# A change to a kernel

A Trainium2 kernel in raw Bass. Each change is traced through the code before it is run; then its result is given, and at the end why.

## The inputs

The reference program's inputs, by name, type and shape:

~~~text
x: float32 [8, 1024, 256]
adj: float32 [8, 1024, 1024]
L0_gnn_W_q: float32 [256, 256]
L0_gnn_b_q: float32 [256]
L0_gnn_W_k: float32 [256, 256]
L0_gnn_b_k: float32 [256]
L0_gnn_W_v: float32 [256, 256]
L0_gnn_b_v: float32 [256]
L0_gnn_w_g: float32 [512]
L0_gnn_b_g: float32 []
L1_gnn_fc_w: float32 [256, 256]
L1_gnn_fc_b: float32 [256]
L1_gnn_q_w: float32 [1, 256]
L1_gnn_q_b: float32 [1]
L1_gnn_k_w: float32 [1, 256]
L1_gnn_k_b: float32 [1]
L2_gnn_Wq: float32 [256, 256]
L2_gnn_bq: float32 [256]
L2_gnn_Wk: float32 [256, 256]
L2_gnn_bk: float32 [256]
L2_gnn_Wv: float32 [256, 256]
L2_gnn_bv: float32 [256]
L2_gnn_Wo: float32 [256, 256]
L2_gnn_bo: float32 [256]
L2_gnn_g1: float32 [256]
L2_gnn_b1: float32 [256]
L2_gnn_g2: float32 [256]
L2_gnn_b2: float32 [256]
L2_gnn_Wf1: float32 [256, 1024]
L2_gnn_bf1: float32 [1024]
L2_gnn_Wf2: float32 [1024, 256]
L2_gnn_bf2: float32 [256]
L3_gnn_Wq: float32 [256, 256]
L3_gnn_bq: float32 [256]
L3_gnn_Wk: float32 [256, 256]
L3_gnn_bk: float32 [256]
L3_gnn_Wv: float32 [256, 256]
L3_gnn_bv: float32 [256]
L3_gnn_Wo: float32 [256, 256]
L3_gnn_bo: float32 [256]
L3_gnn_gamma: float32 [256]
L3_gnn_beta: float32 [256]
~~~

## The kernel

This version passes the check below. Parts that the changes do not touch are left out, as marked.

~~~python
from contextlib import ExitStack
import concourse.bass as bass
from concourse import mybir
P = 128
B, N, D = 8, 1024, 256
H = 8
HD = D // H
F = 4 * D
NT = N // P
DC = D // P
FC = F // P
HG = 4
UNITS = H * NT
GROUPS = UNITS // 8
PAIRS = GROUPS // 2
HALF = 512
LAG = 3
PROBS = 4
SCALE = float(HD) ** -0.5
LN_EPS = 1e-5
# ... lines 21 to 30 left out
STACK = [0, 2, 3]
LAST_STEP = 8 * (GROUPS - 1) + 22
class Ring:
    def __init__(self, banks):
        self.banks, self.index, self.owner, self.nth, self.count = banks, {}, [], [], {"act": 0, "dve": 0, "lo": 0}
        self.lo_done, self.hi_done, self.slots = {}, {}, []
    def add(self, key, owner, split=False):
        self.index[key] = len(self.owner)
        self.owner.append(owner)
        self.count[owner] += 1
        if split:
            self.lo_done[key] = len(self.lo_done) + 1
            if owner == "act":
                self.slots.append(key)
            else:
                self.hi_done[key] = self.count[owner]
        self.nth.append(self.lo_done[key] if owner == "lo" else self.count[owner])
# ... lines 48 to 55 left out
def turn_ring():
    ring = Ring(3)
    def attention(a):
        for s in range(LAST_STEP + 1):
            u = s - LAG
            if 0 <= u < UNITS:
                ring.add((a, "P", u, 0), "act")
                ring.add((a, "P", u, 1), "dve")
            if s >= 20 and (s - 20) % 8 == 0:
                ring.add((a, "O", (s - 20) // 8), "dve")
            if a and s >= 29 and (s - 29) % 16 == 0:
                ring.add((a, "T", (s - 29) // 16), "act")
            if a and s >= 30 and (s - 30) % 16 == 0:
                ring.add((a, "W", (s - 30) // 16), "dve")
    attention(0)
    for t in range(NT):
        ring.add(("gat", t, 0), "act")
        ring.add(("gat", t, 1), "dve")
# ... lines 74 to 86 stand in the diff
def first_ring():
    ring = Ring(4)
    projections(ring, 0)
# ... lines 90 to 109 stand in the diff
    return ring
COLS = {}
_at = 0
for _name, _n in (("bq0", DC), ("bk0", DC), ("bq1", DC), ("bk1", DC), ("bq2", DC), ("bk2", DC), ("g1", DC),
# ... lines 114 to 116 left out
    COLS[_name] = _at
    _at += _n
NCOLS = _at
def graph_layers(nc, t):
    ctx = ExitStack()
    def sb(name, shape, dt=F32):
        return ctx.enter_context(nc.sbuf_tensor(name, shape, dt))
    def sem(name):
        return ctx.enter_context(nc.semaphore(name))
    ident = sb("ident", [P, P])
    vec = sb("vec", [P, NCOLS])
    w_qkv = [sb(f"w_qkv{a}", [P, 3, 2, DC, D], F16) for a in range(3)]
    w_o = [None] + [sb(f"w_o{a}", [P, DC, D]) for a in (1, 2)]
    w_fc = sb("w_fc", [P, 2, DC, D], F16)
    w_up = sb("w_up", [P, 2, DC, F], F16)
    w_down = sb("w_down", [P, 2, FC, D], F16)
    rows = sb("rows", [P, 11, D])
    R_BV, R_BO, R_BF2, R_GAMMA, R_BETA, R_WGA, R_FCB, R_QW = (0, 1, 2), (None, 3, 4), 5, 6, 7, 8, 9, 10
    wide_wg = sb("wide_wg", [P, 2, DC, P], F16)
    wide_kw = sb("wide_kw", [P, DC, P])
    x_sb = sb("x_sb", [P, NT, D])
    ring_adj = sb("ring_adj", [P, 4, N])
# ... lines 139 to 142 left out
    v_sb = sb("v_sb", [P, NT, D])
    col_row = sb("col_row", [P, N])
# ... lines 145 to 150 left out
    xT = flat[:, 0:DC * N].bitcast(F16).rearrange("p (s c n) -> p s c n", s=2, c=DC)
    x_next = ring_adj[:, 0:2, :].rearrange("p s (t d) -> p (s t) d", d=D)
    normed = flat[:, 2048:4096].rearrange("p (t d) -> p t d", t=NT)
    wide_slots = flat[:, 4096:6144].rearrange("p (i n) -> p i n", i=4)
    parts = flat[:, 6144:10240].bitcast(F16).rearrange("p (w s g n) -> p w s g n", w=2, s=2, g=2)
    products = flat[:, 2048:4096].rearrange("p (t d) -> p t d", t=NT)
    featT = flat[:, 10240:12288].rearrange("p (c n) -> p c n", c=DC)
    gat_pt = flat[:, 12288:14336].rearrange("p (b m n) -> p b m n", b=2, m=NT)
    y_sb = flat[:, 14336:16384].rearrange("p (t d) -> p t d", t=NT)
    act_up = flat[:, 8192:16384].bitcast(F16).rearrange("p (s f n) -> p s f n", s=2, f=FC)
# ... lines 161 to 163 left out
    row_add = small[:, 152:160]
    stats = small[:, 160:208].rearrange("p (t s) -> p t s", t=NT)
    mean_var = small[:, 208:224].rearrange("p (t s) -> p t s", t=NT)
    var_eps, rstd = small[:, 224:232], small[:, 232:240]
    low_units = sb("low_units", [P, PROBS])
    bank_sc = ctx.enter_context(nc.psum_tensor("bank_sc", [P, 4, HALF], F32))
    bank_tr = ctx.enter_context(nc.psum_tensor("bank_tr", [P, 3, HALF], F32))
    bank_o = ctx.enter_context(nc.psum_tensor("bank_o", [P, 2 * P], F32))
    def col(name, c=0):
        return vec[:, COLS[name] + c:COLS[name] + c + 1]
# ... lines 174 to 212 left out
        def _(sp):
            for dst, src in loads:
                sp.dma_start(dst, src).then_inc(w_in, 16)
            sp.wait_ge(w_in, 16 * len(loads))
        @block.gpsimd
        def _(pool):
            pool.memset(ident[:, :], 0.0).then_inc(id_zero, 1)
            pool.wait_ge(id_zero, 1)
            pool.affine_select(out=ident[:, :], in_=ident[:, :], compare_op=ALU.not_equal, fill=1.0, base=0,
                               pattern=[[-1, P]], channel_multiplier=1).then_inc(id_ready, 1)
        @block.tensor
        def _(pe):
            pe.wait_ge(id_ready, 1)
            pe.wait_ge(w_in, 16 * len(loads))
            for i in range(len(turned)):
                if i >= 4:
                    pe.wait_ge(w_copied, i - 3)
                for ci in range(DC):
                    for co in range(DC):
                        last = pe.transpose(bank_sc[:, i % 4, (ci * DC + co) * P:(ci * DC + co + 1) * P],
                                            raw[:, i, co, ci * P:(ci + 1) * P], ident[:, :])
                last.then_inc(w_turned, 1)
        @block.scalar
        def _(act):
            act.wait_ge(w_in, 16 * len(loads))
            for _, staged, (hi, _) in straight:
                act.activation(hi, staged, ACT.Copy).then_inc(w_hi, 1)
# ... lines 240 to 268 left out
    turn, dense = turn_ring(), dense_ring()
    parts_out = [sem("q_parts_out"), sem("k_parts_out")]
    x_in, x_res_in = sem("x_in"), sem("x_res_in")
    adj_in = [sem(f"adj_in{i}") for i in range(4)]
    cat_in = [sem(f"cat_in{g}") for g in range(2)]
    y_out = sem("y_out")
# ... lines 275 to 281 stand in the diff
    v_stats, v_normed, v_leaky = sem("v_stats"), sem("v_normed"), sem("v_leaky")
# ... lines 283 to 289 stand in the diff
    late_cat, late_sems = sem("late_cat"), []
    late_sems += [late_cat, x_res_in, y_out]
    X_DONE = [GROUPS, GROUPS + NT, GROUPS + NT + PAIRS, GROUPS + NT + 2 * PAIRS, GROUPS + NT + 3 * PAIRS]
    exps_before = [0, UNITS + NT, 2 * UNITS + NT]
    v_low_before = exps_before
    pvs_before = [0, GROUPS + NT, 2 * GROUPS + NT]
    def unit(u):
        p, g, n, j = u // 16, u // 8 % 2, u // 4 % 2, u % 4
        return p, g, n, HG * g + j, 2 * p + n
    def turned_by(a, group, owner):
# ... lines 300 to 311 stand in the diff
    def x_of(item):
        return t["x"][item].rearrange("o (t p) d -> p (o t) d", p=P)
# ... lines 314 to 320 stand in the diff
                for r, part in enumerate(order):
                    sp.dma_start(cat[32 * r:32 * r + 32, HG * g:HG * g + HG, :],
                                 spill[w, g, part].rearrange("(j d) n -> d j n", j=HG)).then_inc(done[g], 16)
    STACK_DMAS = 8
    def sp_layer0(sp, item, st):
# ... lines 326 to 331 left out
        sp_stack_parts(sp, st.ring, 0, st.stacks, (cat_in[0], late_cat))
    def sp_layer0_end(sp, st):
# ... lines 334 to 366 stand in the diff
            last = pe.matmul(out, lhs(l, c), rhs(r, c), start=(k == 0), stop=(k == len(steps) - 1))
        return last
    def pe_product(pe, ring, key, lhs, rhs, chunks=DC):
        pe_accumulate(pe, pe_bank(pe, ring, key), lhs, rhs, chunks).then_inc(pe_dense, 1)
    def pe_rows_product(pe, ring, key, lhs, rhs, chunks=DC):
        out = pe_bank(pe, ring, key)
# ... lines 373 to 392 stand in the diff
    def act_evacuate(act, ring, key, dst, func=ACT.Copy, **kw):
        act.wait_ge(pe_dense, ring.filled(key))
        act.activation(dst, bank_sc[:, ring.bank(key), :], func, **kw).then_inc(dense_free["act"], 1)
    def act_split(act, ring, key, hi, func=ACT.Copy, **kw):
# ... lines 397 to 403 left out
        act.wait_ge(pe_dense, ring.filled(key))
        act.activation(hi, bank_sc[:, ring.bank(key), :], func, **kw)
        act.activation(wide_slots[:, k % 4, :], bank_sc[:, ring.bank(key), :], func, **kw
                       ).then_inc(dense_free["act"], 1)
# ... lines 408 to 433 stand in the diff
    class Own:
        def __init__(self, dve):
            self.dve, self.n = dve, 0
        def mark(self, ins):
            self.n += 1
            ins.then_inc(v_own, 1)
        def wait(self):
            self.dve.wait_ge(v_own, self.n)
# ... lines 442 to 444 left out
    def dve_split(dve, ring, key, hi, lo):
        if key in ring.hi_done:
            dve.wait_ge(a_hi, ring.hi_done[key])
            whole = bank_sc[:, ring.bank(key), :]
        else:
# ... lines 450 to 466 stand in the diff
        dve.tensor_tensor(v_sb[:, 2 * i:2 * i + 2, :],
# ... lines 468 to 480 stand in the diff
            sp.dma_start(x_next, x_of(slice(0, 1))).then_inc(x_in, 16)
            sp.dma_start(x_sb[:, :, :], x_of(slice(0, 1))).then_inc(x_res_in, 16)
# ... lines 483 to 495 stand in the diff
            act_layer0_start(act, before_loop)
            act_layer0_end(act, before_loop)
        @block.vector
        def _(dve):
            own = Own(dve)
            dve_layer0_start(dve, own, before_loop)
            dve_layer0_end(dve, before_loop)
# ... lines 503 to 507 left out
    with nc.Fori(0, B) as b:
        next_item = bass.ds((b + 1) % B, 1)
        with nc.Block() as block:
# ... lines 511 to 536 left out
            def _(pool):
                def clip(i):
                    tile = ring_adj[:, i % 4, :]
                    pool.wait_ge(adj_in[i % 4], 16 * (i // 4))
                    pool.tensor_scalar(tile, tile, ADJ_MIN, None, ALU.max).then_inc(p_clip, 1)
# ... lines 542 to 548 stand in the diff
                        pool.tensor_scalar(tile, tile, 1.0, -NEG_INF, ALU.subtract, ALU.mult).then_inc(p_bias, 1)
                        return
                    k, gate = i - 2 * NT, col_row[:, :]
# ... lines 552 to 555 left out
                    pool.tensor_scalar(gate, tile, 0.75, 0.25, ALU.mult, ALU.add).then_inc(p_gate, 1)
                    pool.wait_ge(p_gate, 3 * k + 1)
                    pool.tensor_scalar(gate, gate, GATE_MIN, None, ALU.max).then_inc(p_gate, 1)
                    pool.tensor_scalar(tile, tile, 2.0, -1.0, ALU.mult, ALU.add).then_inc(p_gate, 1)
# ... lines 560 to 581 stand in the diff
                    p, g, n, h, tile = unit(u)
                    if a == 0 and u == 8:
# ... lines 584 to 603 left out
                def attention(a, meanwhile=None):
                    for s in range(LAST_STEP + 1):
# ... lines 606 to 640 left out
                        if a and s >= 29 and (s - 29) % 16 == 0:
# ... lines 642 to 646 left out
                            for c in range(DC):
                                for n in range(2):
                                    last = pe.transpose(bank_tr[:, turn.bank(key), (2 * c + n) * P:(2 * c + n + 1) * P],
                                                        o_nat[:, n, c * P:(c + 1) * P], ident[:, :])
                            last.then_inc(pe_turn, 1)
                        if a and s >= 30 and (s - 30) % 16 == 0:
# ... lines 653 to 656 left out
                            for n in range(2):
                                for c in range(DC):
                                    last = pe.matmul(bank_tr[:, turn.bank(key), n * D:(n + 1) * D],
# ... lines 660 to 684 stand in the diff
                        turn_probs(("gat", s), probs[:, s % PROBS, :], s)
                    n = s - 1
                    if n >= 0:
                        for i in range(2):
                            k = turn.index[("gat", n, i)]
                            pe.wait_ge(turn_free[turn.owner[k]], turn.nth[k])
                        if n == 0:
                            pe.wait_ge(dense_free["dve"], dense.nth[dense.index[(1, "feat", 3)]])
                            pe.wait_ge(dense_free["act"], dense.nth[dense.index[(1, "k", 1)]])
# ... lines 694 to 722 stand in the diff
                    tile = ring_adj[:, i % 4, :]
                    if i < NT:
                        if i >= 4:
                            act.wait_ge(adj_in[i % 4], 16 * (i // 4))
# ... lines 727 to 736 left out
                def attention(a, meanwhile=None):
                    first = STACK[a] * NT
                    for s in range(LAST_STEP + 1):
# ... lines 740 to 762 left out
                        if a and s >= 29 and (s - 29) % 16 == 0:
                            pair = (s - 29) // 16
                            if pair >= 1:
# ... lines 766 to 780 stand in the diff
                    if s < NT:
                        if s >= PROBS:
                            act.wait_ge(pe_turn, turn.filled(("gat", s - PROBS, 1)))
                        act.activation(probs[:, s % PROBS, :], col_row[:, :], ACT.Identity,
                                       bias=row_add[:, s:s + 1]).then_inc(a_line, 1)
                    n = s - 1
                    if 0 <= n < NT:
                        act.wait_ge(v_leaky, n + 1)
                        act.activation(probs[:, n % PROBS, :], probs[:, n % PROBS, :], ACT.Exp, scale=-1.0,
                                       bias=low2[:, n:n + 1], accum_out=sums[:, n:n + 1]).then_inc(a_exp, 1)
                    n = s - 2
                    if n >= 0:
# ... lines 793 to 811 stand in the diff
                act_layer0_end(act, in_loop)
            @block.vector
            def _(dve):
                own = Own(dve)
# ... lines 816 to 830 left out
                def finish(a, group):
# ... lines 832 to 839 left out
                    ins = dve.tensor_tensor(
# ... lines 841 to 865 left out
                def attention(a, meanwhile=None):
                    for s in range(LAST_STEP + 1):
                        if s < UNITS:
                            biased(a, s)
                        u = s - LAG
                        if 0 <= u < UNITS:
                            group = u // 8
                            if u % 8 == 0 and group >= 2:
                                dve.wait_ge(pe_pv, pvs_before[a] + group - 1)
# ... lines 875 to 880 stand in the diff
                            finish(a, (s - 20) // 8)
                        if a and s >= 30 and (s - 30) % 16 == 0:
                            project_out(a, (s - 30) // 16)
                def row_stats(tiles):
                    for i in tiles:
                        own.mark(dve.bn_stats(stats[:, i, :], x_sb[:, i, :]))
# ... lines 887 to 919 stand in the diff
                        dve.wait_ge(a_line, s + 1)
                        dve.wait_ge(p_bias, NT + s - 1)
                        dve.tensor_tensor_reduce(buf, buf, ring_adj[:, s % 4, :], -1.0, BIG, ALU.add, ALU.min,
# ... lines 923 to 929 left out
                    if 0 <= n < NT:
                        if n >= 2:
                            dve.wait_ge(pe_pv, GROUPS + n - 1)
                        take_turned(("gat", n, 1), gat_pt[:, n % 2, 4:8, :])
                    n = s - 4
                    if 0 <= n < NT:
# ... lines 936 to 960 stand in the diff
                    dve.tensor_tensor(xs, xs, bank_sc[:, dense.bank(("ffn", "down", i)), :].rearrange(
# ... lines 962 to 973 stand in the diff
    nc.sync.wait_ge(x_res_in, 16)
# ... lines 975 to 997 left out
~~~

## The check

Each version is built for the chip and then run in the instruction-level simulator with its race detector on. The run must end, and the outputs must be finite and agree with the reference within bounds. A version can fail by a data race, a semaphore race, a deadlock, NaN or inf, wrong values, a read of memory that it has not written, or a refusal by the build. The simulator fills memory that was never written with NaN and refuses most reads of bytes that still belong to an earlier tile.

## Change 1, to the kernel above

~~~diff
--- before.py
+++ after.py
@@ -74,13 +74,22 @@
     attention(1)
     attention(2)
     return ring
+QK = [(0, 0, 0), (0, 1, 0), (0, 0, 1), (0, 1, 1), (1, 0, 0), (1, 0, 1), (1, 1, 0), (1, 1, 1)]
+UP = [(f, h) for h in range(2) for f in range(FC)]
 def projections(ring, layer):
-    for i in range(4):
-        ring.add((layer, "xT", i), "act" if layer == 2 else "lo", split=True)
+    def x_half(h):
+        for i in (2 * h, 2 * h + 1):
+            ring.add((layer, "xT", i), "act" if layer == 2 else "lo", split=True)
+    x_half(0)
     if layer == 0:
+        x_half(1)
         for i in range(2):
             ring.add((0, "c", i), "act")
+    if layer == 3:
+        ring.add(("ffn", "down", 3), "dve")
     for i in range(8):
+        if layer and i == 2:
+            x_half(1)
         ring.add((layer, "qk", i), "act", split=True)
     for i in range(4):
         ring.add((layer, "v", i), "dve")
@@ -90,20 +99,27 @@
     return ring
 def dense_ring():
     ring = Ring(4)
-    for i in range(4):
-        ring.add((1, "xT", i), "lo", split=True)
-    for i in range(4):
+    for h in range(2):
+        for i in (2 * h, 2 * h + 1):
+            ring.add((1, "xT", i), "lo", split=True)
+        if h == 0:
+            for i in range(2):
+                ring.add((1, "feat", i), "dve")
+        for c in range(DC):
+            ring.add((1, "featT", c, h), "act")
+    ring.add((1, "k", 0), "act")
+    for i in (2, 3):
         ring.add((1, "feat", i), "dve")
-    for i in range(4):
-        ring.add((1, "featT", i), "act")
-    for i in range(2):
-        ring.add((1, "k", i), "act")
+    ring.add((1, "k", 1), "act")
     projections(ring, 2)
-    for i in range(4):
+    for i in (0, 1):
         ring.add(("ffn", "xT", i), "act", split=True)
     for i in range(2 * FC):
+        if i == 4:
+            for x in (2, 3):
+                ring.add(("ffn", "xT", x), "act", split=True)
         ring.add(("ffn", "up", i), "act", split=True)
-    for i in range(4):
+    for i in range(3):
         ring.add(("ffn", "down", i), "dve")
     projections(ring, 3)
     projections(ring, 0)
@@ -275,7 +291,7 @@
     pe_dense, pe_scores, pe_turn, pe_pv = sem("pe_dense"), sem("pe_scores"), sem("pe_turn"), sem("pe_pv")
     dense_free = {"act": sem("dense_free_act"), "dve": sem("dense_free_dve")}
     turn_free = {"act": sem("turn_free_act"), "dve": sem("turn_free_dve")}
-    a_hi = sem("a_hi")
+    a_hi, v_bias = sem("a_hi"), sem("v_bias")
     v_low, v_lo, v_x, v_rowadd, v_own = (sem("v_low"), sem("v_lo"), sem("v_x"),
                                                     sem("v_rowadd"), sem("v_own"))
     dense_free["lo"] = v_lo
@@ -283,7 +299,7 @@
     a_exp, a_ln, a_o, a_line = sem("a_exp"), sem("a_ln"), sem("a_o"), sem("a_line")
     p_gate = sem("p_gate")
     p_clip, p_own, p_bias, p_rstd = sem("p_clip"), sem("p_own"), sem("p_bias"), sem("p_rstd")
-    batch_sems = [p_gate, *parts_out, x_in, *adj_in, *cat_in, pe_dense, pe_scores, pe_turn, pe_pv,
+    batch_sems = [v_bias, p_gate, *parts_out, x_in, *adj_in, *cat_in, pe_dense, pe_scores, pe_turn, pe_pv,
                   dense_free["act"], dense_free["dve"],
                   *turn_free.values(), a_hi, v_low, v_lo, v_x, v_rowadd, v_own, v_stats, v_normed, v_leaky,
                   a_exp, a_ln, a_o, a_line, p_clip, p_own, p_bias, p_rstd]
@@ -300,12 +316,12 @@
         return max(turn.nth[turn.index[(a, "P", u, i)]] for u in range(8 * group, 8 * group + 8) for i in range(2)
                    if turn.owner[turn.index[(a, "P", u, i)]] == owner)
     class Stage:
-        def __init__(self, ring, stacks, rowadd, adj, ln, own, bias):
-            self.ring, self.stacks, self.rowadd = ring, stacks, rowadd
-            self.adj, self.ln, self.own, self.bias = adj, ln, own, bias
-    before_loop = Stage(first_ring(), stacks=0, rowadd=0, adj=0, ln=0, own=0, bias=0)
-    in_loop = Stage(dense, stacks=2, rowadd=1, adj=4 * NT // 4 - 1, ln=3 * NT - 2, own=NT - 2,
-                    bias=3 * NT - 2)
+        def __init__(self, ring, stacks, rowadd, adj, ln):
+            self.ring, self.stacks, self.rowadd, self.adj, self.ln = ring, stacks, rowadd, adj, ln
+    before_loop = Stage(first_ring(), stacks=0, rowadd=0, adj=0, ln=0)
+    in_loop = Stage(dense, stacks=2, rowadd=1, adj=NT - 1, ln=3 * NT - 2)
+    def gat_bank(n):
+        return (dense.index[(2, "xT", 0)] + n) % 4
     def sp_load_adj(sp, item, i):
         sp.dma_start(ring_adj[:, i % 4, :], t["adj"][item, (i % NT) * P:(i % NT + 1) * P, :].rearrange(
             "o p m -> p (o m)")).then_inc(adj_in[i % 4], 16)
@@ -314,7 +330,7 @@
     def sp_stack_parts(sp, ring, layer, stacks, done):
         for g in range(2):
             for w in range(2):
-                sp.wait_ge(v_lo, ring.lo_done[layer, "qk", 4 * g + 2 * w + 1])
+                sp.wait_ge(v_lo, max(ring.lo_done[layer, "qk", i] for i in range(8) if QK[i][0:2] == (g, w)))
                 sp.dma_start(spill[w, g].rearrange("s p n -> p s n"), parts[:, w, :, g, :]).then_inc(parts_out[w], 16)
             for w, (cat, order) in enumerate(((q_cat, (0, 0, 1, 1)), (k_cat, (0, 1, 0, 1)))):
                 sp.wait_ge(parts_out[w], 16 * (2 * stacks + g + 1))
@@ -334,33 +350,25 @@
         for i in range(4):
             sp.wait_ge(adj_in[i], 16 * (st.adj + 1))
         sp.wait_ge(cat_in[0], 16 * STACK_DMAS * (st.stacks + 1))
-    def pool_soul_bias(pool, n, ln, own):
+    def pool_soul_bias(pool, n):
         tile = ring_adj[:, n % 4, :]
-        pool.wait_ge(a_ln, ln)
+        pool.wait_ge(a_ln, n - 1)
         pool.tensor_tensor(tile, tile, col_row[:, :], ALU.add).then_inc(p_own, 1)
-        pool.wait_ge(p_own, own)
+        pool.wait_ge(p_own, n - 1)
         pool.tensor_scalar(tile, tile, row_add[:, n:n + 1], None, ALU.add).then_inc(p_bias, 1)
-    def pool_layer0(pool, st):
-        pool.wait_ge(dense_free["act"], st.ring.nth[st.ring.index[(0, "c", 1)]])
-        pool.wait_ge(v_rowadd, st.rowadd + 1)
-        for n in range(2):
-            pool_soul_bias(pool, n, st.ln + n + 1, st.own + n + 1)
     def pe_bank(pe, ring, key):
         ring.wait_free(pe, key, dense_free)
         return bank_sc[:, ring.bank(key), :]
-    def pe_turn_x(pe, ring, layer, src, ready=None):
-        for i in range(4):
-            if ready is not None:
-                ready(i // 2)
+    def pe_turn_x(pe, ring, layer, src, h):
+        for i in (2 * h, 2 * h + 1):
             out = pe_bank(pe, ring, (layer, "xT", i))
             for q in range(4):
                 last = pe.transpose(out[:, q * P:(q + 1) * P],
                                     src[:, 4 * (i // 2) + q, (i % 2) * P:(i % 2 + 1) * P], ident[:, :])
             last.then_inc(pe_dense, 1)
     TERMS = ((0, 0), (0, 1), (1, 0))
-    def pe_xT_there(pe, ring, layer, halves=(0, 1)):
-        for h in halves:
-            pe.wait_ge(v_lo, ring.lo_done[layer, "xT", 2 * h + 1])
+    def pe_xT_there(pe, ring, layer, h):
+        pe.wait_ge(v_lo, ring.lo_done[layer, "xT", 2 * h + 1])
     def pe_accumulate(pe, out, lhs, rhs, chunks):
         steps = [(c, l, r) for c in range(chunks) for l, r in TERMS]
         for k, (c, l, r) in enumerate(steps):
@@ -373,20 +381,26 @@
         for n in range(2):
             last = pe_accumulate(pe, out[:, n * D:(n + 1) * D], lambda s, c: lhs(n, s, c), rhs, chunks)
         last.then_inc(pe_dense, 1)
-    def pe_project(pe, ring, a):
+    def pe_qk(pe, ring, a, pieces):
         layer, w = STACK[a], w_qkv[a]
-        for i in range(8):
-            g, m, h = i // 4, i // 2 % 2, i % 2
+        for i in pieces:
+            g, m, h = QK[i]
             pe_product(pe, ring, (layer, "qk", i), lambda s, c: w[:, m, s, c, g * P:(g + 1) * P],
                        lambda s, c: xT[:, s, c, h * HALF:(h + 1) * HALF])
+    def pe_v(pe, ring, a):
         for i in range(4):
-            pe_rows_product(pe, ring, (layer, "v", i),
+            pe_rows_product(pe, ring, (STACK[a], "v", i),
                             lambda n, s, c: xT[:, s, c, (2 * i + n) * P:(2 * i + n + 1) * P],
-                            lambda s, c: w[:, 2, s, c, :])
+                            lambda s, c: w_qkv[a][:, 2, s, c, :])
+    def pe_layer0_end(pe, st):
+        pe_qk(pe, st.ring, 0, range(8))
+        pe_v(pe, st.ring, 0)
     def pe_layer0_start(pe, st):
         pe.wait_ge(x_in, 16)
-        pe_turn_x(pe, st.ring, 0, x_next)
-        pe_xT_there(pe, st.ring, 0)
+        for h in range(2):
+            pe_turn_x(pe, st.ring, 0, x_next, h)
+        for h in range(2):
+            pe_xT_there(pe, st.ring, 0, h)
         for i in range(2):
             pe_product(pe, st.ring, (0, "c", i), lambda s, c: wide_wg[:, s, c, :],
                        lambda s, c: xT[:, s, c, i * HALF:(i + 1) * HALF])
@@ -408,26 +422,28 @@
     def xT_half(i, part):
         return xT[:, part, i % 2, (i // 2) * HALF:(i // 2 + 1) * HALF]
     def qk_half(i, part):
-        return parts[:, i // 2 % 2, part, i // 4, (i % 2) * HALF:(i % 2 + 1) * HALF]
-    def act_take_xT(act, ring, layer, gain=None, shift=None):
-        for i in range(4):
+        g, m, h = QK[i]
+        return parts[:, m, part, g, h * HALF:(h + 1) * HALF]
+    def act_take_xT(act, ring, layer, h, gain=None, shift=None):
+        for i in (2 * h, 2 * h + 1):
             if gain is None:
                 act_split(act, ring, (layer, "xT", i), xT_half(i, 0))
             else:
                 act_split(act, ring, (layer, "xT", i), xT_half(i, 0), ACT.Identity, bias=col(shift, i % 2),
                           scale=col(gain, i % 2))
-    def act_take_qk(act, ring, a):
-        for i in range(8):
-            g, m = i // 4, i // 2 % 2
+    def act_take_qk(act, ring, a, pieces):
+        for i in pieces:
+            g, m, _ = QK[i]
             bias = col(f"bk{a}", g) if m else col(f"sbq{a}", g)
             act_split(act, ring, (STACK[a], "qk", i), qk_half(i, 0), ACT.Identity, bias=bias,
                       scale=1.0 if m else SCALE)
     def act_layer0_start(act, st):
-        act_take_xT(act, st.ring, 0)
+        for h in range(2):
+            act_take_xT(act, st.ring, 0, h)
         for i in range(2):
             act_evacuate(act, st.ring, (0, "c", i), col_row[:, i * HALF:(i + 1) * HALF])
     def act_layer0_end(act, st):
-        act_take_qk(act, st.ring, 0)
+        act_take_qk(act, st.ring, 0, range(8))
         for n in range(2):
             act.wait_ge(adj_in[n], 16 * (st.adj + 1))
             act.activation(ring_adj[:, n, :], ring_adj[:, n, :], ACT.Ln, bias=col("log_eps")).then_inc(a_ln, 1)
@@ -450,17 +466,18 @@
             dve.wait_ge(dense_free["act"], ring.nth[ring.index[key]])
             whole = wide_slots[:, ring.slots.index(key) % 4, :]
         dve.tensor_tensor(lo, whole, hi, ALU.subtract).then_inc(v_lo, 1)
-    def dve_split_xT(dve, ring, layer):
-        for i in range(4):
+    def dve_split_xT(dve, ring, layer, h):
+        for i in (2 * h, 2 * h + 1):
             dve_split(dve, ring, (layer, "xT", i), xT_half(i, 0), xT_half(i, 1))
-    def dve_row_sums(dve, own, src, r, add):
-        for n in range(NT):
+    def dve_row_sums(dve, own, src, r, tiles):
+        for n in tiles:
             own.mark(dve.tensor_tensor_reduce(products[:, n, :], src[:, n, :], rows[:, r, :], 1.0, 0.0, ALU.mult,
                                               ALU.add, low[:, n:n + 1]))
+    def dve_row_add(dve, own, add):
         own.wait()
         dve.tensor_scalar(row_add, low, add, None, ALU.add).then_inc(v_rowadd, 1)
-    def dve_split_qk(dve, ring, a):
-        for i in range(8):
+    def dve_split_qk(dve, ring, a, pieces):
+        for i in pieces:
             dve_split(dve, ring, (STACK[a], "qk", i), qk_half(i, 0), qk_half(i, 1))
     def dve_take_rows(dve, ring, key, i, r):
         dve.wait_ge(pe_dense, ring.filled(key))
@@ -468,13 +485,21 @@
                           bank_sc[:, ring.bank(key), :].rearrange("p (n d) -> p n d", n=2),
                           rows[:, r:r + 1, :].to_broadcast([P, 2, D]), ALU.add).then_inc(dense_free["dve"], 1)
     def dve_layer0_start(dve, own, st):
-        dve_split_xT(dve, st.ring, 0)
+        for h in range(2):
+            dve_split_xT(dve, st.ring, 0, h)
         dve.wait_ge(x_in, 16)
-        dve_row_sums(dve, own, x_next, R_WGA, col("bg"))
+        dve_row_sums(dve, own, x_next, R_WGA, range(NT))
+        dve_row_add(dve, own, col("bg"))
     def dve_layer0_end(dve, st):
-        dve_split_qk(dve, st.ring, 0)
+        dve_split_qk(dve, st.ring, 0, range(8))
         for i in range(4):
             dve_take_rows(dve, st.ring, (0, "v", i), i, R_BV[0])
+        for n in range(2):
+            tile = ring_adj[:, n, :]
+            dve.wait_ge(a_ln, st.ln + n + 1)
+            dve.scalar_tensor_tensor(out=tile, in0=tile, scalar=row_add[:, n:n + 1], in1=col_row[:, :], op0=ALU.add,
+                                     op1=ALU.add).then_inc(v_bias, 1)
+        dve.wait_ge(v_bias, 2)
     with nc.Block() as block:
         @block.sync
         def _(sp):
@@ -483,13 +508,10 @@
             sp_layer0(sp, slice(0, 1), before_loop)
             sp_layer0_end(sp, before_loop)
             sp.sem_inc(y_out, 16)
-        @block.gpsimd
-        def _(pool):
-            pool_layer0(pool, before_loop)
         @block.tensor
         def _(pe):
             pe_layer0_start(pe, before_loop)
-            pe_project(pe, before_loop.ring, 0)
+            pe_layer0_end(pe, before_loop)
         @block.scalar
         def _(act):
             act.preload_act_table_set("natural_log_exp_and_others")
@@ -542,7 +564,7 @@
                 def bias(i):
                     tile = ring_adj[:, i % 4, :]
                     if i < NT:
-                        pool_soul_bias(pool, i, i - 1, i - 1)
+                        pool_soul_bias(pool, i)
                         return
                     pool.wait_ge(adj_in[i % 4], 16 * (i // 4))
                     if i < 2 * NT:
@@ -560,22 +582,23 @@
                     pool.wait_ge(p_gate, 3 * k + 3)
                     pool.wait_ge(a_ln, NT - 2 + k + 1)
                     pool.tensor_tensor(tile, tile, gate, ALU.add).then_inc(p_bias, 1)
-                def reciprocal_std(n):
-                    pool.wait_ge(v_stats, n + 1)
-                    pool.tensor_tensor(rstd, var_eps, vec[:, COLS["minus_half"]:COLS["minus_half"] + NT], ALU.pow
-                                       ).then_inc(p_rstd, 1)
+                def reciprocal_std(nth, start, end):
+                    pool.wait_ge(v_stats, nth + 1)
+                    half = vec[:, COLS["minus_half"] + start:COLS["minus_half"] + end]
+                    pool.tensor_tensor(rstd[:, start:end], var_eps[:, start:end], half, ALU.pow).then_inc(p_rstd, 1)
                 for i in range(2, 2 * NT):
                     bias(i)
-                reciprocal_std(0)
+                reciprocal_std(0, 0, 4)
+                reciprocal_std(1, 4, 8)
                 for i in range(2 * NT, 3 * NT):
                     bias(i)
                 clip(3 * NT)
                 clip(3 * NT + 1)
-                reciprocal_std(1)
+                reciprocal_std(2, 0, 4)
+                reciprocal_std(3, 4, 8)
                 for i in range(3 * NT + 2, 4 * NT):
                     clip(i)
-                reciprocal_std(2)
-                pool_layer0(pool, in_loop)
+                reciprocal_std(4, 0, NT)
             @block.tensor
             def _(pe):
                 def scores(a, u):
@@ -660,25 +683,35 @@
                                                      o_T[:, c, n * P:(n + 1) * P], w_o[a][:, c, :],
                                                      start=(c == 0), stop=(c == DC - 1))
                             last.then_inc(pe_turn, 1)
-                attention(0)
-                pe.wait_ge(v_x, X_DONE[0])
-                pe_turn_x(pe, dense, 1, x_sb)
-                pe_xT_there(pe, dense, 1)
-                for i in range(4):
-                    pe_rows_product(pe, dense, (1, "feat", i),
-                                    lambda n, s, c: xT[:, s, c, (2 * i + n) * P:(2 * i + n + 1) * P],
-                                    lambda s, c: w_fc[:, s, c, :])
-                for i in range(4):
-                    c, h = i // 2, i % 2
-                    pe_product(pe, dense, (1, "featT", i), lambda s, k: w_fc[:, s, k, c * P:(c + 1) * P],
-                               lambda s, k: xT[:, s, k, h * HALF:(h + 1) * HALF])
-                pe.wait_ge(dense_free["act"], dense.nth[dense.index[(1, "featT", 3)]])
-                for i in range(2):
-                    out = pe_bank(pe, dense, (1, "k", i))
+                def layer1_turn_x(h):
+                    pe.wait_ge(v_x, GROUPS // 2 * (h + 1))
+                    pe_turn_x(pe, dense, 1, x_sb, h)
+                def features(tile_pairs):
+                    for i in tile_pairs:
+                        pe_rows_product(pe, dense, (1, "feat", i),
+                                        lambda n, s, c: xT[:, s, c, (2 * i + n) * P:(2 * i + n + 1) * P],
+                                        lambda s, c: w_fc[:, s, c, :])
+                def features_turned(h):
                     for c in range(DC):
-                        last = pe.matmul(out, wide_kw[:, c, :], featT[:, c, i * HALF:(i + 1) * HALF], start=(c == 0),
+                        pe_product(pe, dense, (1, "featT", c, h), lambda s, k: w_fc[:, s, k, c * P:(c + 1) * P],
+                                   lambda s, k: xT[:, s, k, h * HALF:(h + 1) * HALF])
+                def k_product(h):
+                    pe.wait_ge(dense_free["act"], dense.nth[dense.index[(1, "featT", 1, h)]])
+                    out = pe_bank(pe, dense, (1, "k", h))
+                    for c in range(DC):
+                        last = pe.matmul(out, wide_kw[:, c, :], featT[:, c, h * HALF:(h + 1) * HALF], start=(c == 0),
                                          stop=(c == DC - 1))
                     last.then_inc(pe_dense, 1)
+                attention(0, lambda: layer1_turn_x(0))
+                pe_xT_there(pe, dense, 1, 0)
+                features((0, 1))
+                features_turned(0)
+                layer1_turn_x(1)
+                pe_xT_there(pe, dense, 1, 1)
+                features_turned(1)
+                k_product(0)
+                features((2, 3))
+                k_product(1)
                 for s in range(NT + 1):
                     if s < NT:
                         pe.wait_ge(a_exp, UNITS + s + 1)
@@ -694,29 +727,50 @@
                         if n >= 4:
                             pe.wait_ge(v_x, X_DONE[0] + n - 3)
                         for m in range(NT):
-                            last = pe.matmul(bank_sc[:, n % 4, 0:D], gat_pt[:, n % 2, m, :], v_sb[:, m, :],
+                            last = pe.matmul(bank_sc[:, gat_bank(n), 0:D], gat_pt[:, n % 2, m, :], v_sb[:, m, :],
                                              start=(m == 0), stop=(m == NT - 1))
                         last.then_inc(pe_pv, 1)
-                pe_turn_x(pe, dense, 2, normed, lambda h: pe.wait_ge(v_normed, 4 * (h + 1)))
-                pe_xT_there(pe, dense, 2)
-                pe_project(pe, dense, 1)
-                attention(1)
-                pe_turn_x(pe, dense, "ffn", normed, lambda h: pe.wait_ge(v_normed, NT + 4 * (h + 1)))
-                pe_xT_there(pe, dense, "ffn")
-                for i in range(2 * FC):
-                    f, h = i // 2, i % 2
+                def turn_normed(n, layer, h):
+                    pe.wait_ge(v_normed, n * NT + 4 * (h + 1))
+                    pe_turn_x(pe, dense, layer, normed, h)
+                def down(pieces):
+                    for i in pieces:
+                        pe_rows_product(pe, dense, ("ffn", "down", i),
+                                        lambda n, s, f: act_up[:, s, f, (2 * i + n) * P:(2 * i + n + 1) * P],
+                                        lambda s, f: w_down[:, s, f, :], FC)
+                turn_normed(0, 2, 0)
+                pe.wait_ge(v_x, X_DONE[1])
+                pe_xT_there(pe, dense, 2, 0)
+                pe_qk(pe, dense, 1, (0, 1))
+                turn_normed(0, 2, 1)
+                pe_xT_there(pe, dense, 2, 1)
+                pe_qk(pe, dense, 1, range(2, 8))
+                pe_v(pe, dense, 1)
+                attention(1, lambda: turn_normed(1, "ffn", 0))
+                pe_xT_there(pe, dense, "ffn", 0)
+                for i, (f, h) in enumerate(UP):
+                    if i == 4:
+                        turn_normed(1, "ffn", 1)
+                    if i == FC:
+                        pe_xT_there(pe, dense, "ffn", 1)
                     pe_product(pe, dense, ("ffn", "up", i), lambda s, c: w_up[:, s, c, f * P:(f + 1) * P],
                                lambda s, c: xT[:, s, c, h * HALF:(h + 1) * HALF])
+                pe.wait_ge(v_lo, dense.lo_done["ffn", "up", FC - 1])
+                down((0, 1))
                 pe.wait_ge(v_lo, dense.lo_done["ffn", "up", 2 * FC - 1])
-                for i in range(4):
-                    pe_rows_product(pe, dense, ("ffn", "down", i),
-                                    lambda n, s, f: act_up[:, s, f, (2 * i + n) * P:(2 * i + n + 1) * P],
-                                    lambda s, f: w_down[:, s, f, :], FC)
-                pe_turn_x(pe, dense, 3, x_sb, lambda h: pe.wait_ge(v_x, X_DONE[2] + 2 * (h + 1)))
-                pe_xT_there(pe, dense, 3)
-                pe_project(pe, dense, 2)
+                down((2,))
+                pe.wait_ge(v_x, X_DONE[2] + 2)
+                pe_turn_x(pe, dense, 3, x_sb, 0)
+                down((3,))
+                pe_xT_there(pe, dense, 3, 0)
+                pe_qk(pe, dense, 2, (0, 1))
+                pe.wait_ge(v_x, X_DONE[2] + 4)
+                pe_turn_x(pe, dense, 3, x_sb, 1)
+                pe_xT_there(pe, dense, 3, 1)
+                pe_qk(pe, dense, 2, range(2, 8))
+                pe_v(pe, dense, 2)
                 attention(2, lambda: pe_layer0_start(pe, in_loop))
-                pe_project(pe, dense, 0)
+                pe_layer0_end(pe, in_loop)
             @block.scalar
             def _(act):
                 def log(i):
@@ -766,15 +820,18 @@
                                 act.wait_ge(pe_turn, turn.filled((a, "W", pair - 1)))
                             take_turned((a, "T", pair), o_T[:, :, :].rearrange("p c n -> p (c n)"))
                 act.preload_act_table_set("natural_log_exp_and_others")
-                attention(0)
-                act_take_xT(act, dense, 1)
-                for i in range(4):
-                    c, h = i // 2, i % 2
-                    act_evacuate(act, dense, (1, "featT", i), featT[:, c, h * HALF:(h + 1) * HALF], ACT.Identity,
-                                 bias=col("fcb", c))
-                for i in range(2):
-                    act_evacuate(act, dense, (1, "k", i), col_row[:, i * HALF:(i + 1) * HALF], ACT.Identity,
+                attention(0, lambda: act_take_xT(act, dense, 1, 0))
+                def take_k(h):
+                    act_evacuate(act, dense, (1, "k", h), col_row[:, h * HALF:(h + 1) * HALF], ACT.Identity,
                                  bias=col("kb"))
+                for h in range(2):
+                    if h:
+                        act_take_xT(act, dense, 1, h)
+                    for c in range(DC):
+                        act_evacuate(act, dense, (1, "featT", c, h), featT[:, c, h * HALF:(h + 1) * HALF],
+                                     ACT.Identity, bias=col("fcb", c))
+                for h in range(2):
+                    take_k(h)
                 act.wait_ge(v_rowadd, 1)
                 act.wait_ge(dense_free["act"], dense.nth[dense.index[(1, "k", 1)]])
                 for s in range(NT + 2):
@@ -793,19 +850,23 @@
                         if n >= 2:
                             act.wait_ge(pe_pv, GROUPS + n - 1)
                         take_turned(("gat", n, 0), gat_pt[:, n % 2, 0:4, :])
-                act_take_xT(act, dense, 2, "g1", "b1")
+                act_take_xT(act, dense, 2, 0, "g1", "b1")
+                act_take_qk(act, dense, 1, (0, 1))
+                act_take_xT(act, dense, 2, 1, "g1", "b1")
                 log(2 * NT)
-                act_take_qk(act, dense, 1)
+                act_take_qk(act, dense, 1, range(2, 8))
                 log(2 * NT + 1)
-                attention(1)
-                act_take_xT(act, dense, "ffn", "g2", "b2")
-                for i in range(2 * FC):
-                    f, h = i // 2, i % 2
+                attention(1, lambda: act_take_xT(act, dense, "ffn", 0, "g2", "b2"))
+                for i, (f, h) in enumerate(UP):
+                    if i == 4:
+                        act_take_xT(act, dense, "ffn", 1, "g2", "b2")
                     act_split(act, dense, ("ffn", "up", i), act_up[:, 0, f, h * HALF:(h + 1) * HALF], ACT.Gelu,
                               bias=col("bf1", f))
                 act.preload_act_table_set("natural_log_exp_and_others")
-                act_take_xT(act, dense, 3)
-                act_take_qk(act, dense, 2)
+                act_take_xT(act, dense, 3, 0)
+                act_take_qk(act, dense, 2, (0, 1))
+                act_take_xT(act, dense, 3, 1)
+                act_take_qk(act, dense, 2, range(2, 8))
                 log(3 * NT)
                 log(3 * NT + 1)
                 attention(2, lambda: act_layer0_start(act, in_loop))
@@ -875,6 +936,11 @@
                             if a == 0 and u == 14:
                                 dve.wait_ge(y_out, 16)
                             take_turned((a, "P", u, 1), pt[:, group % 2, u % 8, 4:8, :])
+                        if a == 1 and s == LAST_STEP - 12:
+                            variance(slice(0, 4))
+                        if a == 1 and s == LAST_STEP - 8:
+                            dve.wait_ge(pe_pv, pvs_before[1] + GROUPS - 1)
+                            normalise(1, 0)
                         if s == LAST_STEP - 4 and meanwhile:
                             meanwhile()
                         if s >= 20 and (s - 20) % 8 == 0:
@@ -887,33 +953,37 @@
                     own.wait()
                     for i in tiles:
                         own.mark(dve.bn_aggr(mean_var[:, i, :], stats[:, i, :]))
-                def norm(n, rest):
-                    row_stats(rest)
+                def variance(tiles):
                     own.wait()
-                    dve.tensor_scalar(var_eps, mean_var[:, :, 1], LN_EPS, None, ALU.add).then_inc(v_stats, 1)
-                    dve.wait_ge(p_rstd, n + 1)
-                    if n == 2:
-                        for i in range(NT):
-                            own.mark(dve.scalar_tensor_tensor(out=y_sb[:, i, :], in0=x_sb[:, i, :],
-                                                              scalar=mean_var[:, i, 0:1], in1=rows[:, R_GAMMA, :],
-                                                              op0=ALU.subtract, op1=ALU.mult))
-                        own.wait()
-                        for i in range(NT):
-                            dve.scalar_tensor_tensor(out=y_sb[:, i, :], in0=y_sb[:, i, :], scalar=rstd[:, i:i + 1],
-                                                     in1=rows[:, R_BETA, :], op0=ALU.mult, op1=ALU.add
-                                                     ).then_inc(v_normed, 1)
-                        return
-                    for i in range(NT):
+                    dve.tensor_scalar(var_eps[:, tiles], mean_var[:, tiles, 1], LN_EPS, None, ALU.add
+                                      ).then_inc(v_stats, 1)
+                def normalise(n, h):
+                    dve.wait_ge(p_rstd, 2 * n + h + 1)
+                    for i in range(4 * h, 4 * h + 4):
                         dve.tensor_scalar(normed[:, i, :], x_sb[:, i, :], mean_var[:, i, 0:1], rstd[:, i:i + 1],
                                           ALU.subtract, ALU.mult).then_inc(v_normed, 1)
-                    dve.wait_ge(v_normed, (n + 1) * NT)
-                attention(0)
-                dve.wait_ge(v_x, X_DONE[0])
-                dve_split_xT(dve, dense, 1)
-                for i in range(4):
-                    dve_take_rows(dve, dense, (1, "feat", i), i, R_FCB)
-                dve.wait_ge(dense_free["dve"], dense.nth[dense.index[(1, "feat", 3)]])
-                dve_row_sums(dve, own, v_sb, R_QW, col("qb"))
+                def output():
+                    row_stats((NT - 2, NT - 1))
+                    variance(slice(0, NT))
+                    dve.wait_ge(p_rstd, 5)
+                    for i in range(NT):
+                        own.mark(dve.scalar_tensor_tensor(out=y_sb[:, i, :], in0=x_sb[:, i, :],
+                                                          scalar=mean_var[:, i, 0:1], in1=rows[:, R_GAMMA, :],
+                                                          op0=ALU.subtract, op1=ALU.mult))
+                    own.wait()
+                    for i in range(NT):
+                        dve.scalar_tensor_tensor(out=y_sb[:, i, :], in0=y_sb[:, i, :], scalar=rstd[:, i:i + 1],
+                                                 in1=rows[:, R_BETA, :], op0=ALU.mult, op1=ALU.add
+                                                 ).then_inc(v_normed, 1)
+                attention(0, lambda: dve_split_xT(dve, dense, 1, 0))
+                for h in range(2):
+                    for i in (2 * h, 2 * h + 1):
+                        dve_take_rows(dve, dense, (1, "feat", i), i, R_FCB)
+                    if h == 0:
+                        dve_split_xT(dve, dense, 1, 1)
+                    dve.wait_ge(dense_free["dve"], dense.nth[dense.index[(1, "feat", 2 * h + 1)]])
+                    dve_row_sums(dve, own, v_sb, R_QW, range(4 * h, 4 * h + 4))
+                dve_row_add(dve, own, col("qb"))
                 for s in range(NT + 5):
                     if s < NT:
                         buf = probs[:, s % PROBS, :]
@@ -936,25 +1006,39 @@
                         dve.wait_ge(a_exp, UNITS + n + 1)
                         link(dve.reciprocal(recip[:, n:n + 1], sums[:, n:n + 1]))
                         dve.wait_ge(pe_pv, GROUPS + n + 1)
-                        dve.scalar_tensor_tensor(out=x_sb[:, n, :], in0=bank_sc[:, n % 4, 0:D],
+                        dve.scalar_tensor_tensor(out=x_sb[:, n, :], in0=bank_sc[:, gat_bank(n), 0:D],
                                                  scalar=recip[:, n:n + 1], in1=x_sb[:, n, :], op0=ALU.mult,
                                                  op1=ALU.add).then_inc(v_x, 1)
                     if 1 <= n <= NT:
                         dve.wait_ge(v_x, X_DONE[0] + n)
                         row_stats([n - 1])
-                norm(0, [])
-                dve_split_xT(dve, dense, 2)
-                dve_split_qk(dve, dense, 1)
+                    if n == 4:
+                        variance(slice(0, 4))
+                    if n == 5:
+                        normalise(0, 0)
+                variance(slice(4, 8))
+                dve_split_xT(dve, dense, 2, 0)
+                normalise(0, 1)
+                dve_split_qk(dve, dense, 1, (0, 1))
+                dve_split_xT(dve, dense, 2, 1)
+                dve_split_qk(dve, dense, 1, range(2, 8))
                 for i in range(4):
                     dve_take_rows(dve, dense, (2, "v", i), i, R_BV[1])
-                attention(1)
-                norm(1, (NT - 2, NT - 1))
-                dve_split_xT(dve, dense, "ffn")
-                for i in range(2 * FC):
-                    f, h = i // 2, i % 2
+                dve.wait_ge(v_normed, NT)
+                attention(1, lambda: dve_split_xT(dve, dense, "ffn", 0))
+                row_stats((NT - 2, NT - 1))
+                variance(slice(4, 8))
+                for i, (f, h) in enumerate(UP):
+                    if i == 2:
+                        normalise(1, 1)
+                    if i == 4:
+                        dve_split_xT(dve, dense, "ffn", 1)
                     dve_split(dve, dense, ("ffn", "up", i),
                               *(act_up[:, s, f, h * HALF:(h + 1) * HALF] for s in range(2)))
+                dve.wait_ge(v_normed, 2 * NT)
                 for i in range(4):
+                    if i == 3:
+                        dve_split_xT(dve, dense, 3, 0)
                     xs = x_sb[:, 2 * i:2 * i + 2, :]
                     link(dve.tensor_tensor(xs, xs, rows[:, R_BF2:R_BF2 + 1, :].to_broadcast([P, 2, D]), ALU.add))
                     dve.wait_ge(pe_dense, dense.filled(("ffn", "down", i)))
@@ -962,12 +1046,13 @@
                         "p (n d) -> p n d", n=2), ALU.add).then_inc(dense_free["dve"], 1)
                     dve.wait_ge(dense_free["dve"], dense.nth[dense.index[("ffn", "down", i)]])
                     dve.sem_inc(v_x, 1)
-                dve_split_xT(dve, dense, 3)
-                dve_split_qk(dve, dense, 2)
+                dve_split_qk(dve, dense, 2, (0, 1))
+                dve_split_xT(dve, dense, 3, 1)
+                dve_split_qk(dve, dense, 2, range(2, 8))
                 for i in range(4):
                     dve_take_rows(dve, dense, (3, "v", i), i, R_BV[2])
                 attention(2, lambda: dve_layer0_start(dve, own, in_loop))
-                norm(2, (NT - 2, NT - 1))
+                output()
                 dve_layer0_end(dve, in_loop)
         clear_semaphores()
     nc.sync.wait_ge(y_out, 16)
~~~

### Trace

1. Hunks in order.
 - Rings: `projections` splits xT into halves. For layer 3 it puts `("ffn","down",3)` after xT 0,1. `dense_ring` is reordered.
 - `v_bias` is added to `batch_sems`. `Stage` loses `own` and `bias`, and `gat_bank` is new.
 - `sp_stack_parts` waits by `QK`.
 - `pool_layer0` is removed, and DVE biases ring_adj slots 0 and 1 in `dve_layer0_end`.
 - PE, ACT and DVE helpers take halves or pieces.
 - The Pool issues five `reciprocal_std` calls.
 - PE, ACT and DVE bodies are reordered. `variance` and `normalise` run early at GAT s=8 and s=9 and at attention 1 s=66 and s=70.

2. Dense ring against PE order. Ring: xT0 0, xT1 1, feat0,1 2-3, featT(·,0) 4-5, xT2,3 6-7, featT(·,1) 8-9, k0 10, feat2,3 11-12, k1 13. PE issues turn(0), features(0,1), features_turned(0), turn(1), features_turned(1), k0, features(2,3), k1, which is the same order. Layer 2 is 14-29: xT0,1; qk0,1; xT2,3; qk2-7; v. FFN: xT 30,31; up0-3 32-35; xT 36,37; up4-15 38-49; down0-2 50-52. Layer 3: xT 53,54; down3 55; qk0,1 56,57; xT 58,59. PE matches each, down 3 after `pe_turn_x(..., 3, x_sb, 0)` included.

3. Counting semaphores. Does `v_lo` rise in ring order? DVE splits: layer 1 xT 0, then 1; layer 2 xT0, qk(0,1), xT1, qk rest; FFN xT0, up0-3, xT1 at i==4, up4-15; layer 3 xT0 at down i==3, qk(0,1), xT1, rest. This equals the ring. ACT-owned: featT(·,0), featT(·,1), k0, k1, and the rest match. DVE-owned: feat0-3, v, down0-3. Counts agree.

4. GAT banks. `gat_bank(n)` = (14+n)%4 = 2,3,0,1. At n=0 the waits on feat3 and k1 free indices 10-13, all four banks. At n=4 the wait `X_DONE[0] + n - 3` = 9 covers STT 0, the last user of bank 2.

5. Early turn of layer 2. Does xT1 (index 15, bank 3) overwrite GAT n=5 before DVE reads it? PE waits only `v_normed` ≥ 4. These increments come at s=9, where DVE has already issued the STT for n=5 before row_stats([4]) and normalise. The Trainium skill calls the Vector queue strict FIFO. The kernel's own `act_split` leans on the same kind of order, since only its second activation increments. The write of normed 3 also follows a wait on bn_stats issued after STT 5. qk0 and qk1 (banks 0,1) come after `pe.wait_ge(v_x, X_DONE[1])` = 16, so n=6,7 are read. Closed, on same-engine order.

6. rstd chain. `v_stats`: 1 at s=8, 2 after GAT, 3 at s=66, 4 after attention 1, 5 in `output`. Pool waits 1 to 5. `normalise(n,h)` waits 2n+h+1 = 1,2,3,4; output waits 5. WAR on rstd: `dve.wait_ge(v_normed, NT)` before attention 1 and `dve.wait_ge(v_normed, 2 * NT)` before down, so earlier readers are done before v_stats 3 and 5. The half written at v_stats 4 was last read by normalise(0,1), also covered.

7. Deadlock at s=70? Pool reaches `reciprocal_std(2,...)` after clip(24) and clip(25). Slots 0,1 held tiles 4,5 of attention 1, units 32-47, finished well before s=66. The SP loop is left out, so its order is not claimed; nothing printed binds those loads to a later step. In GAT, bias(15) serves s=7, before v_stats 1 at s=8. FFN: PE at up 4 waits v_normed 16; DVE issues normalise(1,1) after up 0,1; Pool is then waiting for v_stats 4, which DVE has given. No cycle.

8. Overlays at s=70. normed is flat 2048:4096, a region reused from attention. DVE waits `pe_pv` ≥ 8+8+7 = 23, so seven groups of attention 1 are through. pt's own definition is left out, but its group%2 indexing makes group 6 the even-half user, as attention 2's existing `meanwhile` also needs for xT. x_sb tiles 0-3 come from pairs 0,1 at s=30,46, before 66. Variance's `own.wait()` covers bn_aggr.

9. x_sb for layer 1: the half wait is 4, then 8. Groups 0-3 cover tiles 0-3, exactly the tiles `4 * (i // 2) + q` reads for i=0,1. Layer 3: v_x ≥ 22 covers down 0,1, tiles 0-3; 24 covers all.

10. act_up against down: UP's first eight are h=0; down 0,1 read columns 0-511 after lo of up 7; down 2 waits for up 15. parts (6144:10240) overlaps act_up (8192:16384). ACT writes parts only after PE's qk0, issued after down 3, so those reads are finished. xT half 0 rewritten for layer 3 follows transposes issued after every up matmul. Closed.

11. DVE stall around down 3: DVE splits xT(3,0) before taking down 3. PE has those transposes queued ahead of down 3, after v_x 22 from down 0,1. ACT takes them after up 15. down3 needs index 51 free, down1. qk0 needs down2. Progress holds.

12. QK pieces. (g,m)=(0,0) is i=0,2; (0,1) is 1,3; (1,0) 4,5; (1,1) 6,7. SP's max over these covers both halves; `qk_half` and weights use the same triple. Pieces 0,1 have h=0, so only xT half 0 is read before half 1 is ready.

13. Moved bias. DVE reads row_add and col_row without waiting v_rowadd or c. Is row_add landed, given the Trainium skill's warning that the drain does not make a DVE read-after-write safe? row_add precedes all the qk splits and four v takes. The tile also waits for a_ln st.ln+n+1, after ACT's qk evacuations; DVE's last qk splits wait on those. PE's v products reuse qk banks. In the loop, own.wait in `output` covers marks issued after row_add. col_row is written by ACT before a_ln. The two biases close with `v_bias` ≥ 2. Pool's first-block removal leaves bias for n≥2, with a_ln n-1 and p_own n-1 unchanged; p_bias at GAT is still NT+s-1, since Pool's in-loop count begins at bias(2).

14. Row sums: v_sb half is read after dense_free for feat 1, then feat 3; products' region is next written by normalise, same engine, after `dve_row_add`'s own.wait. featT half h is waited for by `k_product`.

15. Weighing: the orders, counts and overlays agree. The riskiest access is the layer 2 xT1 transpose into bank 3 beside GAT n=5, closed by `v_normed` ≥ 4 being issued behind that read. Residual risk is in left-out SP and attention lines. The forecast is a pass.

Verdict before the run: it passes the check (chance of passing: 77 in 100).

### Result

The version passed the check.

## Why change 1 passed

A near version failed with a data race:

~~~text
PsumBankConflict: PSUM bank conflict (core 0): DVE READ(bank_sc) and the earlier PE WRITE(bank_sc) both use PSUM bank 3, partitions 0-31, and nothing orders them: the earlier instruction is PE instruction #1284 and engine DVE is only synchronized with PE instructions through #1276.
Prior Instruction I-2415 :  PE Matmult out=[dt.float32@bank_sc_set+1920:[[2048, 128], [1, 128]]] in=[dt.float32@ident_set:[[128, 128], [1, 128]], dt.float32@pt_set+2944:[[16384, 128], [1, 128]]] start_tensor_calc=True stop_tensor_calc=True is_transpose=True tile_size=(128, 128) tile_position=(0, 0)  update:S[pe_dense]++1
[cut]
~~~

From that version to this one:

~~~diff
--- before.py
+++ after.py
@@ -321,4 +321,6 @@
     before_loop = Stage(first_ring(), stacks=0, rowadd=0, adj=0, ln=0)
     in_loop = Stage(dense, stacks=2, rowadd=1, adj=NT - 1, ln=3 * NT - 2)
+    def gat_bank(n):
+        return (dense.index[(2, "xT", 0)] + n) % 4
     def sp_load_adj(sp, item, i):
         sp.dma_start(ring_adj[:, i % 4, :], t["adj"][item, (i % NT) * P:(i % NT + 1) * P, :].rearrange(
@@ -726,5 +728,5 @@
                             pe.wait_ge(v_x, X_DONE[0] + n - 3)
                         for m in range(NT):
-                            last = pe.matmul(bank_sc[:, n % 4, 0:D], gat_pt[:, n % 2, m, :], v_sb[:, m, :],
+                            last = pe.matmul(bank_sc[:, gat_bank(n), 0:D], gat_pt[:, n % 2, m, :], v_sb[:, m, :],
                                              start=(m == 0), stop=(m == NT - 1))
                         last.then_inc(pe_pv, 1)
@@ -738,4 +740,5 @@
                                         lambda s, f: w_down[:, s, f, :], FC)
                 turn_normed(0, 2, 0)
+                pe.wait_ge(v_x, X_DONE[1])
                 pe_xT_there(pe, dense, 2, 0)
                 pe_qk(pe, dense, 1, (0, 1))
@@ -1004,5 +1007,5 @@
                         link(dve.reciprocal(recip[:, n:n + 1], sums[:, n:n + 1]))
                         dve.wait_ge(pe_pv, GROUPS + n + 1)
-                        dve.scalar_tensor_tensor(out=x_sb[:, n, :], in0=bank_sc[:, n % 4, 0:D],
+                        dve.scalar_tensor_tensor(out=x_sb[:, n, :], in0=bank_sc[:, gat_bank(n), 0:D],
                                                  scalar=recip[:, n:n + 1], in1=x_sb[:, n, :], op0=ALU.mult,
                                                  op1=ALU.add).then_inc(v_x, 1)
@@ -1012,5 +1015,5 @@
                     if n == 4:
                         variance(slice(0, 4))
-                    if n == 6:
+                    if n == 5:
                         normalise(0, 0)
                 variance(slice(4, 8))
~~~

The riskiest place is the layer 2 transpose that now starts inside the GAT loop. `(2, "xT", 0)` and `(2, "xT", 1)` are ring indices 14 and 15, banks 2 and 3. `gat_bank(n)` makes the last GAT users of those banks n=4 and n=5. PE's `v_normed` wait of 4 is met by `normalise(0, 0)` at `if n == 5`. DVE issued the n=5 read earlier, and `row_stats([4])` waits on a `bn_stats` issued after that read. Banks 0 and 1 hold n=6 and n=7, and `pe.wait_ge(v_x, X_DONE[1])` (16) holds the qk products off them.

The near version used `n % 4`, so n=7 sat in bank 3, and it normalised at n=6. Its `v_normed` wait could release PE before DVE read n=7. The message fits exactly: output offset 1920 is bank 3, column 384, and input 2944 is `normed` tile 3, column 128, the last transpose of xT 1. The DVE read is likely n=7, since the message does not name its instruction.

The deciding rule, no unordered accesses by two engines to one bank and quadrant, comes from the message and the PSUM skill page. The bank map comes from the code. The near version with only some of these edits was not run.

The trace in hindsight. The forecast was right. Step 5 decided it, with step 4 giving the bank map: n=5 in bank 3 is read ahead of the fourth `v_normed` increment, and n=6 and n=7 are covered by the `v_x` wait of 16. Steps 7 and 8 rested partly on left-out SP lines and the unprinted definition of `pt`. Step 13 closed the `row_add` read on the `a_ln` wait. The result settles, for the simulator only, the doubts about the early `normalise` at s=70, the reordered rings and the moved bias. The run proves nothing further about the chip.

To carry over. When a ring-managed product is started before a hand-indexed loop over the same PSUM banks has drained, compute both bank sequences and check that the wait releasing the product follows the read of the last loop trip in each bank it takes.
